# A change to a kernel

A Trainium2 kernel in raw Bass. Each change is traced through the code before it is run; then its result is given, and at the end why.

## The inputs

From the reference program:

~~~python
kernel_name = 'mk_xattn_ffn_d1_seqx_r8_71bc03'
~~~

The reference program's inputs, by name, type and shape:

~~~text
x: float32 [16, 128, 128]
ctx_1024: float32 [16, 128, 128]
L0_xattn_Wq: float32 [8, 64]
L0_xattn_bq: float32 [64]
L0_xattn_Wk: float32 [8, 64]
L0_xattn_bk: float32 [64]
L0_xattn_Wv: float32 [8, 64]
L0_xattn_bv: float32 [64]
L0_xattn_Wo: float32 [1024, 128]
L0_xattn_bo: float32 [128]
L0_ffn_router_w: float32 [128, 8]
L0_ffn_wv: float32 [8, 128, 512]
L0_ffn_sv: float32 [8, 1, 512]
L0_ffn_w: float32 [8, 128, 512]
L0_ffn_s: float32 [8, 1, 512]
L0_ffn_w1: float32 [8, 512, 128]
L0_ffn_s1: float32 [8, 1, 128]
~~~

## The kernel

This version passes the check below. Parts that the changes do not touch are left out, as marked.

~~~python
from contextlib import ExitStack
import concourse.bass as bass
from concourse import mybir
ALU = mybir.AluOpType
ACT = mybir.ActivationFunctionType
AX_X = mybir.AxisListType.X
F32 = mybir.dt.float32
I32 = mybir.dt.int32
P = 128
NT = 16
G = 4
NG = NT // G
H = 16
HD = 8
DK = 64
QW = (HD + 1) * H
E = 8
F = 512
FC = F // P
TOP = 2
ROWW = P + 2
TOKENS = NT * P
REGION = TOKENS + P
TILES = (TOP * TOKENS + E * (P - 1)) // P
SPARE = TOP * G
assert SPARE >= TILES - TOP * TOKENS // P
ROWS = E * REGION + SPARE * P
NOWHERE = 1 << 20
XB = 6
EPS = 1e-5
SCALE = DK ** -0.5
def xattn_moe_kernel(nc, x, ctx, Wq, bq, Wk, bk, Wv, bv, Wo, bo, router_w, wv, sv, w, s, w1, s1, out):
    stack = ExitStack()
    with stack:
        def sb(name, shape, dt=F32):
            return stack.enter_context(nc.sbuf_tensor(name, shape, dt))
        def sem(name):
            return stack.enter_context(nc.semaphore(name))
        bank = [stack.enter_context(nc.psum_tensor(f"bank{i}", [P, 512], F32)) for i in range(8)]
        routed = nc.dram_tensor("routed", [ROWS, ROWW], F32, kind="Internal").ap()
        expert_out = nc.dram_tensor("expert_out", [TOP * TOKENS, P], F32, kind="Internal").ap()
        ident = sb("ident", [P, P])
        ones = sb("ones", [P, P])
        before = sb("before", [P, P])
# ... lines 45 to 47 left out
        pause_dve, pause_act = sb("pause_dve", [P, 1]), sb("pause_act", [P, 1])
# ... lines 49 to 61 left out
        bv_rep = sb("bv_rep", [P, P])
        wv_diag = sb("wv_diag", [P, HD * (P + H)])
        wo_sb = sb("wo_sb", [P, HD, P])
# ... lines 65 to 69 left out
        router = sb("router", [P, E])
# ... lines 71 to 74 left out
        x2 = sb("x2", [P, NT, P])
# ... lines 76 to 83 left out
        qk = sb("qk", [P, 2, HD, H * H])
        neg_max = sb("neg_max", [P, 2, H])
        shifted = sb("shifted", [P, 2, H, H])
        probs = sb("probs", [P, 2, H, H])
        rowsum = sb("rowsum", [P, 2, H])
        rowinv = sb("rowinv", [P, 2, H])
        pv = sb("pv", [P, 2, H * HD, H])
        z0 = sb("z0", [P, 2, P])
        z = sb("z", [P, 2, P])
        zT = sb("zT", [P, 2, P])
        stats2 = sb("stats2", [P, G, 6])
        mv2 = sb("mv2", [P, G, 2])
        vtmp2 = sb("vtmp2", [P, G])
        rstd2 = sb("rstd2", [P, G])
        shift2 = sb("shift2", [P, G])
        rows = sb("rows", [P, G, TOP, ROWW])
        dest = sb("dest", [P, NT, TOP])
        gates = sb("gates", [P, TOP, G])
        rows_i = rows[:, :, :, :].bitcast(I32)
        xn2 = sb("xn2", [P, G, P])
        xn2T = sb("xn2T", [P, G, P])
        r1 = sb("r1", [P, G])
        r2 = sb("r2", [P, G, E])
        r3 = sb("r3", [P, G, E])
# ... lines 108 to 132 left out
        w1_sb = sb("w1_sb", [P, E * F])
        sv_rows = sb("sv_rows", [E * FC, P])
        sv_col = sb("sv_col", [P, E * FC])
# ... lines 136 to 142 left out
        hidT = x_flat[:, 0:2 * F].rearrange("p (b n) -> p b n", b=2)
        yo = x_flat[:, 2 * F:2 * F + XB * P].rearrange("p (b n) -> p b n", b=XB)
        xs_i = xs[:, :, :].bitcast(I32)
        got = pv[:, :, :, :].rearrange("p a (q m) g -> p (a q) (m g)", q=2)
        fin = qk[:, :, :, :].rearrange("p a (q i) s -> p (a q) (i s)", q=2)
        ld_small, ld_wo, ld_bo, ld_router, ld_sv = (sem(n) for n in (
            "ld_small", "ld_wo", "ld_bo", "ld_router", "ld_sv"))
        ld_x = [sem(f"ld_x{g}") for g in range(NG)]
        ld_ctx = [sem(f"ld_ctx{g}") for g in range(NG)]
        ld_wv, ld_wg, ld_gs, ld_w1, ld_s1 = (sem(n) for n in ("ld_wv", "ld_wg", "ld_gs", "ld_w1", "ld_s1"))
        pool_set = sem("pool_set")
        setup_pe, setup_dve, setup_step = sem("setup_pe"), sem("setup_dve"), sem("setup_step")
# ... lines 155 to 157 left out
        bias_ready, xb_ready, ctx_turned = sem("bias_ready"), sem("xb_ready"), sem("ctx_turned")
        xn_ready, xnT_psum, xnT_ready = sem("xn_ready"), sem("xnT_psum"), sem("xnT_ready")
        q_psum, q_ready, qk_ready = sem("q_psum"), sem("q_ready"), sem("qk_ready")
        s_psum, max_ready, s_shifted = sem("s_psum"), sem("max_ready"), sem("s_shifted")
        p_ready, sum_ready, inv_ready = sem("p_ready"), sem("sum_ready"), sem("inv_ready")
        pv_ready, z0_ready, z_ready = sem("pv_ready"), sem("z0_ready"), sem("z_ready")
        zT_psum, zT_ready, o_psum, x2_ready = (sem(n) for n in ("zT_psum", "zT_ready", "o_psum", "x2_ready"))
        sv_ready = sem("sv_ready")
        st2_ready, w1_scaled, g_scaled = sem("st2_ready"), sem("w1_scaled"), sem("g_scaled")
        mv2_ready, eps2_ready, rstd2_ready, shift2_ready = (
            sem(n) for n in ("mv2_ready", "eps2_ready", "rstd2_ready", "shift2_ready"))
        xn2_ready, carry_ready, meta_ready = sem("xn2_ready"), sem("carry_ready"), sem("meta_ready")
        rows_ready, xn2T_psum, xn2T_ready, logits_psum = (
            sem(n) for n in ("rows_ready", "xn2T_psum", "xn2T_ready", "logits_psum"))
        logits_shifted, logits_exp, picked_ready, rank_psum, pos_ready = (
            sem(n) for n in ("logits_shifted", "logits_exp", "picked_ready", "rank_psum", "pos_ready"))
        route_step = sem("route_step")
        scattered = sem("scattered")
# ... lines 176 to 186 left out
        POOL_SET = 16
        AHEAD = 2
        NORM, LOGITS, PLACES = 7, 8, 9
        SENDS = {9: 2, 10: 2, 11: 2, 12: 2}
        assert sum(SENDS.values()) == G * TOP
        def tile_at(g, j, lag):
            t = g * G + (AHEAD + j - lag)
            if isinstance(t, int) and not 0 <= t < NT:
                return None
            return t, (AHEAD + j - lag) % 2
        def group_at(g, j, lag):
            if (AHEAD + j - lag) % G:
                return None
            n = g + (AHEAD + j - lag) // G
            return None if isinstance(n, int) and not 0 <= n < NG else (n,)
        def second_on(t):
            return not isinstance(t, int) or t >= 2
        def first_on(t):
            return not isinstance(t, int) or t >= 1
        def attention_steps(eng, step):
            for g in (-1, 0):
                for j in range(G):
                    step(g, j)
            with eng.Fori(1, NG - 1) as g:
                for j in range(G):
                    step(g, j)
            for g in (NG - 1, NG):
                for j in range(G):
                    step(g, j)
        SENT = 16 * G * TOP
        full = (TILES - 3) // XB
        assert TILES - 3 == full * XB
        def ffn_steps(eng, step):
            for k in range(-3, XB):
                step(0, k)
            with eng.Fori(1, full) as i:
                for k in range(XB):
                    step(i, k)
            for k in range(3):
                step(full, k)
        def ffn_tile(i, k, ahead):
            c = 1 + k + ahead
            if isinstance(i, int) and not 0 <= i * XB + c < TILES:
                return None
            return i * XB + c, c, i
        def uses(i, c):
            return i + (c // XB + 1)
        with nc.Block() as block:
            @block.sync
            def _(sp):
# ... lines 237 to 256 left out
                def load(i, c):
                    if not (isinstance(i, int) and i == 0):
                        sp.wait_ge(y_sent[c], 16 * i)
                    r0 = sp.value_load(row_off[0:1, bass.ds(i * XB + c, 1)], min_val=0, max_val=ROWS - P)
                    sp.dma_start(xs[:, c, :], routed[bass.ds(r0, P), :]).then_inc(xs_loaded[c], 16)
# ... lines 262 to 269 left out
                for b in range(XB):
                    sp.wait_ge(y_sent[b], 16 * len(range(b, TILES, XB)))
                pairs = expert_out.rearrange("(t p k) d -> p t (k d)", p=P, k=TOP)
                for g in range(NG):
                    sp.dma_start(got[:, g, :].rearrange("p (t n) -> p t n", t=G),
                                 pairs[:, G * g:G * g + G, :]).then_inc(got_rows[g], 16)
                for g in range(NG):
                    sp.wait_ge(fin_ready, g + 1)
                    sp.dma_start(out.rearrange("t p d -> p t d")[:, G * g:G * g + G, :],
                                 x2[:, G * g:G * g + G, :]).then_inc(stored, 16)
                sp.wait_ge(stored, 16 * NG)
            @block.gpsimd
# ... lines 282 to 284 left out
                def built(ins):
                    steps[0] += 1
                    ins.then_inc(pool_set, 1)
                    pool.wait_ge(pool_set, steps[0])
# ... lines 289 to 315 left out
                def spare_tile(n):
                    r0 = E * REGION + n * P
                    pool.dma_start(routed[r0:r0 + P, :], pad_rows[:, :]).then_inc(scattered, 16)
# ... lines 319 to 324 left out
                def step(g, j):
                    if a := group_at(g, j, NORM):
                        n, = a
                        pool.wait_ge(mv2_ready, n * G + G)
                        pool.tensor_tensor(vtmp2[:, :], mv2[:, :, 1], eps[:, 0:G], ALU.add).then_inc(eps2_ready, 1)
                        pool.wait_ge(eps2_ready, n + 1)
                        pool.tensor_tensor(rstd2[:, :], vtmp2[:, :], minus_half[:, 0:G], ALU.pow).then_inc(rstd2_ready, 1)
                    if a := tile_at(g, j, 1):
                        t, b = a
                        if isinstance(t, int) and t == 0:
                            pool.wait_ge(bias_ready, 1)
                            pool.tensor_tensor(xb[:, :, :], x_sb[:, :, :],
                                               out_bias[:, :].unsqueeze(1).to_broadcast([P, NT, P]),
                                               ALU.add).then_inc(xb_ready, 1)
                            pool.wait_ge(ctx_turned, NG)
                        pool.wait_ge(p_ready, t + 1)
                        if second_on(t):
                            pool.wait_ge(z0_ready, t - 1)
                        pool.tensor_tensor(
                            pv[:, b, :, :].rearrange("p (h i) g -> p h i g", h=H),
                            probs[:, b, :, :].unsqueeze(2).to_broadcast([P, H, HD, H]),
                            ctx_ig[:, t, :, :].unsqueeze(1).to_broadcast([P, H, HD, H]), ALU.mult).then_inc(pv_ready, 1)
                    if isinstance(g, int) and g <= 0:
                        spare_tile((g + 1) * G + j)
                    sent = 0
                    for lag, many in SENDS.items():
                        if a := group_at(g, j, lag):
                            n, = a
                            if sent == 0:
                                pool.wait_ge(rows_ready, (n + 2) * TOP)
                                pool.wait_ge(meta_ready, (n + 1) * 2)
                                pool.wait_ge(pos_ready, n + 2)
                            for m in range(sent, sent + many):
                                pool.indirect_dma_start(
                                    out=routed[:, :],
                                    out_offset=bass.IndirectOffsetOnAxis(ap=pos[:, m // TOP, m % TOP:m % TOP + 1], axis=0),
                                    in_=rows[:, m // TOP, m % TOP, :], in_offset=None,
                                    bounds_check=last_row).then_inc(scattered, 16)
                        sent += many
# ... lines 364 to 373 left out
            def _(act):
# ... lines 375 to 386 left out
                def turn(g):
                    at = slice(g * G, g * G + G)
                    act.wait_ge(ld_ctx[g], 16)
                    nc.scalar.copy(ctx_ig[:, at, :, :],
                                   ctx_sb[:, at, :].rearrange("p t (h i) -> p t i h", h=H)).then_inc(ctx_turned, 1)
                turn(0)
                def step(g, j):
# ... lines 394 to 415 left out
                    if a := tile_at(g, j, 1):
                        t, b = a
                        act.wait_ge(s_shifted, t + 1)
                        if second_on(t):
                            act.wait_ge(pv_ready, t - 1)
                            act.wait_ge(sum_ready, t - 1)
                        nc.scalar.activation(probs[:, b, :, :], shifted[:, b, :, :], ACT.Exp).then_inc(p_ready, 1)
                    if a := group_at(g, j, LOGITS):
                        n, = a
                        act.wait_ge(logits_shifted, n + 1)
                        nc.scalar.activation(r3[:, :, :], r2[:, :, :], ACT.Exp).then_inc(logits_exp, 1)
                    if a := tile_at(g, j, 4):
# ... lines 428 to 431 left out
                        for c in range(2):
                            chunk = w1_sb[:, bass.ds((t * 2 + c) * P, P)]
                            nc.scalar.activation(chunk, chunk, ACT.Copy, scale=sv_col[:, bass.ds(t * 2 + c, 1)]).then_inc(w1_scaled, 1)
                    if a := tile_at(g, j, 2):
                        t, b = a
                        act.wait_ge(zT_psum, t + 1)
                        if second_on(t):
                            act.wait_ge(o_psum, t - 1)
                        nc.scalar.copy(zT[:, b, :], bank[4][:, 0:P]).then_inc(zT_ready, 1)
                    if a := tile_at(g, j, 2):
                        t, b = a
                        act.wait_ge(o_psum, t + 1)
                        nc.scalar.copy(x2[:, t, :], bank[5][:, 0:P]).then_inc(x2_ready, 1)
                    if a := group_at(g, j, PLACES):
                        n, = a
                        act.wait_ge(xn2_ready, n * G + G)
                        act.wait_ge(scattered, (n + 1) * SENT)
                        for k in range(TOP):
                            nc.scalar.copy(rows[:, :, k, 0:P], xn2[:, :, :]).then_inc(rows_ready, 1)
                    if a := group_at(g, j, NORM):
                        n, = a
                        act.wait_ge(shift2_ready, n + 1)
                        act.wait_ge(rows_ready, (n + 1) * TOP)
                        act.wait_ge(xn2T_psum, n + 1)
                        for m in range(G):
                            t = n * G + m
                            nc.scalar.activation(xn2[:, m, :], x2[:, t, :], ACT.Identity, scale=rstd2[:, m:m + 1],
                                                 bias=shift2[:, m:m + 1]).then_inc(xn2_ready, 1)
                        act.wait_ge(xn2T_psum, n + 2)
                        act.wait_ge(logits_psum, n + 1)
                        nc.scalar.copy(xn2T[:, :, :].rearrange("p t n -> p (t n)"), bank[6][:, :]).then_inc(xn2T_ready, 1)
                attention_steps(act, step)
                nc.scalar.activation(pause_act[:, :], eps[:, 0:1], ACT.Gelu_apprx_tanh)
                act.wait_ge(table_ready, 1)
# ... lines 466 to 490 left out
            def _(pe):
# ... lines 492 to 496 left out
                nc.tensor.transpose(bank[0][0:DK, 16:17 + HD], k9[:, :], ident[0:HD + 1, 0:HD + 1])
                nc.tensor.transpose(bank[0][:, 32:33 + HD], v9[:, :], ident[0:HD + 1, 0:HD + 1]).then_inc(setup_pe, 1)
                pe.wait_ge(setup_dve, 1)
                nc.tensor.matmul(bank[1][:, 0:HD + 1], qT_rep[:, :, :].rearrange("p h i -> p (h i)"), kT[:, :],
                                 start=True, stop=True)
                nc.tensor.matmul(bank[1][:, 16:17 + HD], bq_rep[:, :], kT[:, :], start=True, stop=True).then_inc(setup_pe, 1)
                pe.wait_ge(setup_dve, 4)
                def output_projection():
                    pe.wait_ge(ld_sv, 16)
                    nc.tensor.transpose(bank[6][:, 0:E * FC], sv_rows[:, :], ident[0:E * FC, 0:E * FC])
                    pe.wait_ge(ld_wo, 16)
                    for c in range(HD):
                        nc.tensor.matmul(bank[4][:, 0:P], wv_diag[:, c * P:c * P + P], wo_sb[:, c, :],
                                         start=(c == 0), stop=(c == HD - 1))
                    for c in range(HD):
                        mm = nc.tensor.matmul(bank[5][:, 0:P], bv_rep[:, :], wo_sb[:, c, :],
                                              start=(c == 0), stop=(c == HD - 1))
                    mm.then_inc(setup_pe, 1)
                def step(g, j):
                    if a := tile_at(g, j, -1):
                        t, b = a
# ... lines 518 to 524 left out
                    if a := tile_at(g, j, -2):
                        t, b = a
                        pe.wait_ge(xn_ready, t + 1)
                        if first_on(t):
                            pe.wait_ge(xnT_ready, t)
                        nc.tensor.transpose(bank[0][:, 0:P], xn[:, b, :], ident[:, :]).then_inc(xnT_psum, 1)
                    if isinstance(g, int) and (g, j) == (-1, 1):
                        output_projection()
                    if a := group_at(g, j, LOGITS):
                        n, = a
                        pe.wait_ge(xn2T_ready, n + 2)
                        pe.wait_ge(pos_ready, n + 1)
                        for m in range(G):
                            mm = nc.tensor.matmul(bank[7][:, m * E:m * E + E], xn2T[:, m, :], router[:, :],
                                                  start=True, stop=True)
                        mm.then_inc(logits_psum, 1)
                    if a := tile_at(g, j, 0):
                        t, b = a
                        pe.wait_ge(qk_ready, t + 1)
# ... lines 544 to 547 left out
                        for i in range(HD):
                            mm = nc.tensor.matmul(bank[2 + b][:, 0:H * H], ident[:, :], qk[:, b, i, :],
                                                  start=False, stop=(i == HD - 1))
                        mm.then_inc(s_psum, 1)
                    if a := group_at(g, j, PLACES):
                        n, = a
                        pe.wait_ge(picked_ready, n + 1)
                        rank = bank[7][:, 64:64 + G * E]
                        flat = picked[:, :, :].rearrange("p t e -> p (t e)")
# ... lines 557 to 569 left out
                    if a := tile_at(g, j, 2):
# ... lines 571 to 574 left out
                        if first_on(t):
                            pe.wait_ge(x2_ready, t)
                        nc.tensor.matmul(bank[5][:, 0:P], zT[:, b, :], o_proj[:, :], start=True, stop=False)
                        nc.tensor.matmul(bank[5][:, 0:P], ident[:, :], xb[:, t, :], start=False, stop=True).then_inc(o_psum, 1)
                    if a := group_at(g, j, NORM):
                        n, = a
                        pe.wait_ge(xn2T_ready, n + 1)
                        for m in range(G):
                            pe.wait_ge(xn2_ready, n * G + (m + 1))
                            mm = nc.tensor.transpose(bank[6][:, m * P:m * P + P], xn2[:, m, :], ident[:, :])
                        mm.then_inc(xn2T_psum, 1)
                pe.wait_ge(ld_router, 16)
                attention_steps(pe, step)
                pe.wait_ge(carry_ready, NG)
                nc.tensor.matmul(bank[6][:, 0:E], ones[:, :], carry[:, :], start=True, stop=True).then_inc(counts_psum, 1)
                pe.wait_ge(table_ready, 1)
                pe.wait_ge(w1_scaled, E * FC)
# ... lines 592 to 631 left out
            def _(dve):
                v = nc.vector
                chain = [0]
                def small(ins):
                    chain[0] += 1
                    ins.then_inc(setup_step, 1)
                    dve.wait_ge(setup_step, chain[0])
# ... lines 639 to 653 left out
                def statistics(g):
                    dve.wait_ge(ld_x[g], 16)
                    for t in range(g * G, g * G + G):
                        v.bn_stats(stats[:, t, :], x_sb[:, t, :]).then_inc(ln1_stats, 1)
                    for t in range(g * G, g * G + G):
                        dve.wait_ge(ln1_stats, t + 1)
                        v.bn_aggr(mv[:, t, :], stats[:, t, :]).then_inc(ln1_mv, 1)
                def shifts(g):
                    at = slice(g * G, g * G + G)
                    dve.wait_ge(ln1_rstd, g + 1)
                    dve.wait_ge(ln1_mv, g * G + G)
                    v.scalar_tensor_tensor(shift[:, at], mv[:, at, 0], -1.0, rstd[:, at], ALU.mult, ALU.mult).then_inc(ln1_shift, 1)
# ... lines 666 to 678 left out
                def output_projection():
                    dve.wait_ge(setup_pe, 3)
                    dve.wait_ge(ld_bo, 16)
                    v.tensor_tensor(out_bias[:, :], bank[5][:, 0:P], bo_b[:, :], ALU.add).then_inc(bias_ready, 1)
                    v.tensor_copy(o_proj[:, :], bank[4][:, 0:P]).then_inc(setup_dve, 1)
                    v.tensor_copy(sv_col[:, :], bank[6][:, 0:E * FC]).then_inc(sv_ready, 1)
                CHAIN = 21
                def step(g, j):
                    done = [0]
                    def routed_step(n, ins):
                        done[0] += 1
                        ins.then_inc(route_step, 1)
                        dve.wait_ge(route_step, n * CHAIN + done[0])
                    def wide(x):
                        return x.unsqueeze(2).to_broadcast([P, G, E])
                    if a := tile_at(g, j, 0):
                        t, b = a
                        if isinstance(t, int) and t < G:
                            dve.wait_ge(ctx_turned, min(t * G + 1, NG))
                        dve.wait_ge(q_ready, t + 1)
                        if second_on(t):
                            dve.wait_ge(s_psum, t - 1)
                        v.tensor_tensor(qk[:, b, :, :].rearrange("p i (h g) -> p i h g", h=H),
                                        q_sb[:, b, 0:HD, :].unsqueeze(3).to_broadcast([P, HD, H, H]),
                                        ctx_ig[:, t, :, :].unsqueeze(2).to_broadcast([P, HD, H, H]),
                                        ALU.mult).then_inc(qk_ready, 1)
                        if isinstance(t, int) and t == 0:
                            output_projection()
                    if a := tile_at(g, j, 1):
                        t, b = a
                        dve.wait_ge(s_psum, t + 1)
                        scores = bank[2 + b][:, 0:H * H].rearrange("p (h g) -> p h g", h=H)
                        v.tensor_reduce(neg_max[:, b, :], scores, AX_X, ALU.max, negate=True).then_inc(max_ready, 1)
                        dve.wait_ge(max_ready, t + 1)
                        if second_on(t):
                            dve.wait_ge(p_ready, t - 1)
                        v.tensor_tensor(shifted[:, b, :, :], scores,
                                        neg_max[:, b, :].unsqueeze(2).to_broadcast([P, H, H]), ALU.add).then_inc(s_shifted, 1)
                    def best_expert(n, k):
                        gate = gates[:, k, :]
                        routed_step(n, v.tensor_reduce(gate, route_p[:, :, :], AX_X, ALU.max))
                        routed_step(n, v.tensor_tensor(eq[:, :, :], route_p[:, :, :], wide(gate), ALU.is_equal))
                        routed_step(n, v.tensor_tensor(eq[:, :, :], eq[:, :, :], rev[:, :, :], ALU.mult))
                        routed_step(n, v.tensor_reduce(best[:, :], eq[:, :, :], AX_X, ALU.max))
                        routed_step(n, v.tensor_tensor(pick[:, k, :, :], rev[:, :, :], wide(best[:, :]), ALU.is_equal))
                    if a := group_at(g, j, LOGITS):
                        n, = a
                        dve.wait_ge(logits_psum, n + 2)
                        logits = bank[7][:, 0:G * E].rearrange("p (t e) -> p t e", t=G)
                        routed_step(n, v.tensor_reduce(r1[:, :], logits, AX_X, ALU.max, negate=True))
                        v.tensor_tensor(r2[:, :, :], logits, wide(r1[:, :]), ALU.add).then_inc(logits_shifted, 1)
                    if a := group_at(g, j, PLACES):
                        n, = a
# ... lines 732 to 734 left out
                        best_expert(n, 1)
                        v.tensor_tensor(picked[:, :, :], pick[:, 0, :, :], pick[:, 1, :, :], ALU.add).then_inc(picked_ready, 1)
                    if a := tile_at(g, j, 2):
                        t, b = a
                        dve.wait_ge(pv_ready, t + 1)
                        v.tensor_reduce(z0[:, b, :], pv[:, b, :, :], AX_X, ALU.add).then_inc(z0_ready, 1)
                    if a := tile_at(g, j, 1):
                        t, b = a
                        dve.wait_ge(p_ready, t + 1)
                        v.tensor_reduce(rowsum[:, b, :], probs[:, b, :, :], AX_X, ALU.add).then_inc(sum_ready, 1)
                        dve.wait_ge(sum_ready, t + 1)
                        v.reciprocal(rowinv[:, b, :], rowsum[:, b, :]).then_inc(inv_ready, 1)
                    if a := tile_at(g, j, 2):
                        t, b = a
                        dve.wait_ge(z0_ready, t + 1)
                        dve.wait_ge(inv_ready, t + 1)
                        if second_on(t):
                            dve.wait_ge(zT_psum, t - 1)
                        v.tensor_tensor(z[:, b, :].rearrange("p (h i) -> p h i", h=H),
                                        z0[:, b, :].rearrange("p (h i) -> p h i", h=H),
                                        rowinv[:, b, :].unsqueeze(2).to_broadcast([P, H, HD]), ALU.mult).then_inc(z_ready, 1)
                    if a := group_at(g, j, NORM):
                        n, = a
                        dve.wait_ge(rstd2_ready, n + 1)
                        v.scalar_tensor_tensor(shift2[:, :], mv2[:, :, 0], -1.0, rstd2[:, :],
                                               ALU.mult, ALU.mult).then_inc(shift2_ready, 1)
                    if a := tile_at(g, j, 3):
                        t, b = a
                        dve.wait_ge(x2_ready, t + 1)
                        m = (AHEAD + j - 3) % G
                        v.bn_stats(stats2[:, m, :], x2[:, t, :]).then_inc(st2_ready, 1)
                        dve.wait_ge(st2_ready, t + 1)
                        v.memset(pause_dve[:, :], 0.0)
                        v.bn_aggr(mv2[:, m, :], stats2[:, m, :]).then_inc(mv2_ready, 1)
                    if a := group_at(g, j, LOGITS):
                        n, = a
                        done[0] = 1
# ... lines 772 to 776 left out
                    if a := group_at(g, j, PLACES):
                        n, = a
                        done[0] = 15
                        dve.wait_ge(rank_psum, n + 1)
                        dve.wait_ge(scattered, (n + 1) * SENT)
                        v.tensor_copy(rows_i[:, :, :, P], dest[:, bass.ds(n * G, G), :]).then_inc(meta_ready, 1)
                        v.tensor_copy(rows[:, :, :, P + 1].rearrange("p t k -> p k t"), gates[:, :, :]).then_inc(meta_ready, 1)
                        rank = bank[7][:, 64:64 + G * E].rearrange("p (t e) -> p t e", t=G)
                        routed_step(n, v.tensor_tensor(slot[:, :, :], rank, region0[:, :, :], ALU.add))
                        for k in range(TOP):
# ... lines 787 to 795 left out
                def table(ins):
                    tab[0] += 1
                    ins.then_inc(table_step, 1)
                    dve.wait_ge(table_step, tab[0])
# ... lines 800 to 820 left out
                def ffn(i, k):
# ... lines 822 to 829 left out
                    if a := ffn_tile(i, k, -1):
# ... lines 831 to 833 left out
                        v.scalar_tensor_tensor(yo[:, c % XB, :], bank[6][:, 0:P], xs[:, c % XB, P + 1:P + 2],
                                               s1_sb[:, bass.ds(off, P)], ALU.mult, ALU.mult).then_inc(yo_ready, 1)
                ffn_steps(dve, ffn)
                for g in range(NG):
                    dve.wait_ge(got_rows[g], 16)
                    two = got[:, g, :].rearrange("p (t k d) -> p t k d", t=G, k=TOP)
                    part = fin[:, g, 0:G * P].rearrange("p (t d) -> p t d", t=G)
                    v.tensor_tensor(part, two[:, :, 0, :], two[:, :, 1, :], ALU.add).then_inc(pair_sum, 1)
                    dve.wait_ge(pair_sum, g + 1)
                    at = x2[:, G * g:G * g + G, :]
                    v.tensor_tensor(at, at, part, ALU.add).then_inc(fin_ready, 1)
_INS = ['x', 'ctx_1024', 'L0_xattn_Wq', 'L0_xattn_bq', 'L0_xattn_Wk', 'L0_xattn_bk', 'L0_xattn_Wv', 'L0_xattn_bv',
        'L0_xattn_Wo', 'L0_xattn_bo', 'L0_ffn_router_w', 'L0_ffn_wv', 'L0_ffn_sv', 'L0_ffn_w', 'L0_ffn_s',
        'L0_ffn_w1', 'L0_ffn_s1']
_OUTS = [((16, 128, 128), 'float32')]
def kernel(**inputs):
# ... lines 850 to 855 left out
    for name in _INS:
        a = _np.ascontiguousarray(inputs[name])
        arrays[f"in_{name}_dram"] = a
        args.append(nc.dram_tensor(f"in_{name}_dram", a.shape, _mybir.dt.from_np(a.dtype), kind="ExternalInput").ap())
    for i, (shape, dtype) in enumerate(_OUTS):
        dt = _mybir.dt.from_np(_np.dtype(dtype))
        args.append(nc.dram_tensor(f"out_{i}_dram", shape, dt, kind="ExternalOutput").ap())
    xattn_moe_kernel(nc, *args)
    r = _run(nc, [arrays], core_ids=[0])
    got = tuple(r.results[0][f"out_{i}_dram"] for i in range(len(_OUTS)))
    return got[0]
~~~

## The check

Each version is built for the chip and then run in the instruction-level simulator with its race detector on. The run must end, and the outputs must be finite and agree with the reference within bounds. A version can fail by a data race, a semaphore race, a deadlock, NaN or inf, wrong values, a read of memory that it has not written, or a refusal by the build. The simulator fills memory that was never written with NaN and refuses most reads of bytes that still belong to an earlier tile.

## Change 1, to the kernel above

~~~diff
--- before.py
+++ after.py
@@ -84,11 +84,10 @@
         qk = sb("qk", [P, 2, HD, H * H])
         neg_max = sb("neg_max", [P, 2, H])
         shifted = sb("shifted", [P, 2, H, H])
-        probs = sb("probs", [P, 2, H, H])
-        rowsum = sb("rowsum", [P, 2, H])
+        sums_in = sb("sums_in", [P, 2, P + H, H])
         rowinv = sb("rowinv", [P, 2, H])
-        pv = sb("pv", [P, 2, H * HD, H])
-        z0 = sb("z0", [P, 2, P])
+        pv, probs = sums_in[:, :, 0:P, :], sums_in[:, :, P:P + H, :]
+        z0 = sb("z0", [P, 2, P + H])
         z = sb("z", [P, 2, P])
         zT = sb("zT", [P, 2, P])
         stats2 = sb("stats2", [P, G, 6])
@@ -143,7 +142,8 @@
         hidT = x_flat[:, 0:2 * F].rearrange("p (b n) -> p b n", b=2)
         yo = x_flat[:, 2 * F:2 * F + XB * P].rearrange("p (b n) -> p b n", b=XB)
         xs_i = xs[:, :, :].bitcast(I32)
-        got = pv[:, :, :, :].rearrange("p a (q m) g -> p (a q) (m g)", q=2)
+        got = [sums_in[:, g // 2, (g % 2) * (P // 2):(g % 2 + 1) * (P // 2), :].rearrange("p m g -> p (m g)")
+               for g in range(NG)]
         fin = qk[:, :, :, :].rearrange("p a (q i) s -> p (a q) (i s)", q=2)
         ld_small, ld_wo, ld_bo, ld_router, ld_sv = (sem(n) for n in (
             "ld_small", "ld_wo", "ld_bo", "ld_router", "ld_sv"))
@@ -159,7 +159,7 @@
         xn_ready, xnT_psum, xnT_ready = sem("xn_ready"), sem("xnT_psum"), sem("xnT_ready")
         q_psum, q_ready, qk_ready = sem("q_psum"), sem("q_ready"), sem("qk_ready")
         s_psum, max_ready, s_shifted = sem("s_psum"), sem("max_ready"), sem("s_shifted")
-        p_ready, sum_ready, inv_ready = sem("p_ready"), sem("sum_ready"), sem("inv_ready")
+        p_ready, inv_ready = sem("p_ready"), sem("inv_ready")
         pv_ready, z0_ready, z_ready = sem("pv_ready"), sem("z0_ready"), sem("z_ready")
         zT_psum, zT_ready, o_psum, x2_ready = (sem(n) for n in ("zT_psum", "zT_ready", "o_psum", "x2_ready"))
         sv_ready = sem("sv_ready")
@@ -271,7 +271,7 @@
                     sp.wait_ge(y_sent[b], 16 * len(range(b, TILES, XB)))
                 pairs = expert_out.rearrange("(t p k) d -> p t (k d)", p=P, k=TOP)
                 for g in range(NG):
-                    sp.dma_start(got[:, g, :].rearrange("p (t n) -> p t n", t=G),
+                    sp.dma_start(got[g].rearrange("p (t n) -> p t n", t=G),
                                  pairs[:, G * g:G * g + G, :]).then_inc(got_rows[g], 16)
                 for g in range(NG):
                     sp.wait_ge(fin_ready, g + 1)
@@ -417,37 +417,8 @@
                         t, b = a
                         act.wait_ge(s_shifted, t + 1)
                         if second_on(t):
-                            act.wait_ge(pv_ready, t - 1)
-                            act.wait_ge(sum_ready, t - 1)
+                            act.wait_ge(z0_ready, t - 1)
                         nc.scalar.activation(probs[:, b, :, :], shifted[:, b, :, :], ACT.Exp).then_inc(p_ready, 1)
-                    if a := group_at(g, j, LOGITS):
-                        n, = a
-                        act.wait_ge(logits_shifted, n + 1)
-                        nc.scalar.activation(r3[:, :, :], r2[:, :, :], ACT.Exp).then_inc(logits_exp, 1)
-                    if a := tile_at(g, j, 4):
-                        t, b = a
-                        if isinstance(t, int) and t == 0:
-                            act.wait_ge(ld_w1, 16)
-                            act.wait_ge(sv_ready, 1)
-                        for c in range(2):
-                            chunk = w1_sb[:, bass.ds((t * 2 + c) * P, P)]
-                            nc.scalar.activation(chunk, chunk, ACT.Copy, scale=sv_col[:, bass.ds(t * 2 + c, 1)]).then_inc(w1_scaled, 1)
-                    if a := tile_at(g, j, 2):
-                        t, b = a
-                        act.wait_ge(zT_psum, t + 1)
-                        if second_on(t):
-                            act.wait_ge(o_psum, t - 1)
-                        nc.scalar.copy(zT[:, b, :], bank[4][:, 0:P]).then_inc(zT_ready, 1)
-                    if a := tile_at(g, j, 2):
-                        t, b = a
-                        act.wait_ge(o_psum, t + 1)
-                        nc.scalar.copy(x2[:, t, :], bank[5][:, 0:P]).then_inc(x2_ready, 1)
-                    if a := group_at(g, j, PLACES):
-                        n, = a
-                        act.wait_ge(xn2_ready, n * G + G)
-                        act.wait_ge(scattered, (n + 1) * SENT)
-                        for k in range(TOP):
-                            nc.scalar.copy(rows[:, :, k, 0:P], xn2[:, :, :]).then_inc(rows_ready, 1)
                     if a := group_at(g, j, NORM):
                         n, = a
                         act.wait_ge(shift2_ready, n + 1)
@@ -457,9 +428,42 @@
                             t = n * G + m
                             nc.scalar.activation(xn2[:, m, :], x2[:, t, :], ACT.Identity, scale=rstd2[:, m:m + 1],
                                                  bias=shift2[:, m:m + 1]).then_inc(xn2_ready, 1)
+                    if a := group_at(g, j, LOGITS):
+                        n, = a
+                        act.wait_ge(logits_shifted, n + 1)
+                        nc.scalar.activation(r3[:, :, :], r2[:, :, :], ACT.Exp).then_inc(logits_exp, 1)
+                    if a := tile_at(g, j, 4):
+                        t, b = a
+                        if isinstance(t, int) and t == 0:
+                            act.wait_ge(ld_w1, 16)
+                            act.wait_ge(sv_ready, 1)
+                        for c in range(2):
+                            chunk = w1_sb[:, bass.ds((t * 2 + c) * P, P)]
+                            nc.scalar.activation(chunk, chunk, ACT.Copy, scale=sv_col[:, bass.ds(t * 2 + c, 1)]).then_inc(w1_scaled, 1)
+                    if a := group_at(g, j, NORM):
+                        n, = a
                         act.wait_ge(xn2T_psum, n + 2)
                         act.wait_ge(logits_psum, n + 1)
                         nc.scalar.copy(xn2T[:, :, :].rearrange("p t n -> p (t n)"), bank[6][:, :]).then_inc(xn2T_ready, 1)
+                    if a := tile_at(g, j, 2):
+                        t, b = a
+                        act.wait_ge(zT_psum, t + 1)
+                        if second_on(t):
+                            act.wait_ge(o_psum, t - 1)
+                        nc.scalar.copy(zT[:, b, :], bank[4][:, 0:P]).then_inc(zT_ready, 1)
+                    if a := tile_at(g, j, 2):
+                        t, b = a
+                        act.wait_ge(o_psum, t + 1)
+                        nc.scalar.copy(x2[:, t, :], bank[5][:, 0:P]).then_inc(x2_ready, 1)
+                    if a := group_at(g, j, PLACES):
+                        n, = a
+                        act.wait_ge(xn2_ready, n * G + G)
+                        act.wait_ge(scattered, (n + 1) * SENT)
+                        for k in range(TOP):
+                            nc.scalar.copy(rows[:, :, k, 0:P], xn2[:, :, :]).then_inc(rows_ready, 1)
+                        nc.scalar.copy(rows_i[:, :, :, P], dest[:, bass.ds(n * G, G), :]).then_inc(meta_ready, 1)
+                        act.wait_ge(picked_ready, n + 1)
+                        nc.scalar.copy(rows[:, :, :, P + 1].rearrange("p t k -> p k t"), gates[:, :, :]).then_inc(meta_ready, 1)
                 attention_steps(act, step)
                 nc.scalar.activation(pause_act[:, :], eps[:, 0:1], ACT.Gelu_apprx_tanh)
                 act.wait_ge(table_ready, 1)
@@ -500,18 +504,18 @@
                 nc.tensor.matmul(bank[1][:, 0:HD + 1], qT_rep[:, :, :].rearrange("p h i -> p (h i)"), kT[:, :],
                                  start=True, stop=True)
                 nc.tensor.matmul(bank[1][:, 16:17 + HD], bq_rep[:, :], kT[:, :], start=True, stop=True).then_inc(setup_pe, 1)
+                pe.wait_ge(setup_dve, 2)
+                pe.wait_ge(ld_sv, 16)
+                nc.tensor.transpose(bank[6][:, 0:E * FC], sv_rows[:, :], ident[0:E * FC, 0:E * FC])
+                pe.wait_ge(ld_wo, 16)
+                for c in range(HD):
+                    nc.tensor.matmul(bank[4][:, 0:P], wv_diag[:, c * P:c * P + P], wo_sb[:, c, :],
+                                     start=(c == 0), stop=(c == HD - 1))
+                for c in range(HD):
+                    mm = nc.tensor.matmul(bank[5][:, 0:P], bv_rep[:, :], wo_sb[:, c, :],
+                                          start=(c == 0), stop=(c == HD - 1))
+                mm.then_inc(setup_pe, 1)
                 pe.wait_ge(setup_dve, 4)
-                def output_projection():
-                    pe.wait_ge(ld_sv, 16)
-                    nc.tensor.transpose(bank[6][:, 0:E * FC], sv_rows[:, :], ident[0:E * FC, 0:E * FC])
-                    pe.wait_ge(ld_wo, 16)
-                    for c in range(HD):
-                        nc.tensor.matmul(bank[4][:, 0:P], wv_diag[:, c * P:c * P + P], wo_sb[:, c, :],
-                                         start=(c == 0), stop=(c == HD - 1))
-                    for c in range(HD):
-                        mm = nc.tensor.matmul(bank[5][:, 0:P], bv_rep[:, :], wo_sb[:, c, :],
-                                              start=(c == 0), stop=(c == HD - 1))
-                    mm.then_inc(setup_pe, 1)
                 def step(g, j):
                     if a := tile_at(g, j, -1):
                         t, b = a
@@ -528,16 +532,6 @@
                         if first_on(t):
                             pe.wait_ge(xnT_ready, t)
                         nc.tensor.transpose(bank[0][:, 0:P], xn[:, b, :], ident[:, :]).then_inc(xnT_psum, 1)
-                    if isinstance(g, int) and (g, j) == (-1, 1):
-                        output_projection()
-                    if a := group_at(g, j, LOGITS):
-                        n, = a
-                        pe.wait_ge(xn2T_ready, n + 2)
-                        pe.wait_ge(pos_ready, n + 1)
-                        for m in range(G):
-                            mm = nc.tensor.matmul(bank[7][:, m * E:m * E + E], xn2T[:, m, :], router[:, :],
-                                                  start=True, stop=True)
-                        mm.then_inc(logits_psum, 1)
                     if a := tile_at(g, j, 0):
                         t, b = a
                         pe.wait_ge(qk_ready, t + 1)
@@ -549,6 +543,13 @@
                             mm = nc.tensor.matmul(bank[2 + b][:, 0:H * H], ident[:, :], qk[:, b, i, :],
                                                   start=False, stop=(i == HD - 1))
                         mm.then_inc(s_psum, 1)
+                    if a := group_at(g, j, NORM):
+                        n, = a
+                        pe.wait_ge(xn2T_ready, n + 1)
+                        for m in range(G):
+                            pe.wait_ge(xn2_ready, n * G + (m + 1))
+                            mm = nc.tensor.transpose(bank[6][:, m * P:m * P + P], xn2[:, m, :], ident[:, :])
+                        mm.then_inc(xn2T_psum, 1)
                     if a := group_at(g, j, PLACES):
                         n, = a
                         pe.wait_ge(picked_ready, n + 1)
@@ -578,11 +579,12 @@
                         nc.tensor.matmul(bank[5][:, 0:P], ident[:, :], xb[:, t, :], start=False, stop=True).then_inc(o_psum, 1)
                     if a := group_at(g, j, NORM):
                         n, = a
-                        pe.wait_ge(xn2T_ready, n + 1)
+                        pe.wait_ge(xn2T_ready, n + 2)
+                        pe.wait_ge(pos_ready, n + 1)
                         for m in range(G):
-                            pe.wait_ge(xn2_ready, n * G + (m + 1))
-                            mm = nc.tensor.transpose(bank[6][:, m * P:m * P + P], xn2[:, m, :], ident[:, :])
-                        mm.then_inc(xn2T_psum, 1)
+                            mm = nc.tensor.matmul(bank[7][:, m * E:m * E + E], xn2T[:, m, :], router[:, :],
+                                                  start=True, stop=True)
+                        mm.then_inc(logits_psum, 1)
                 pe.wait_ge(ld_router, 16)
                 attention_steps(pe, step)
                 pe.wait_ge(carry_ready, NG)
@@ -682,6 +684,7 @@
                     v.tensor_tensor(out_bias[:, :], bank[5][:, 0:P], bo_b[:, :], ALU.add).then_inc(bias_ready, 1)
                     v.tensor_copy(o_proj[:, :], bank[4][:, 0:P]).then_inc(setup_dve, 1)
                     v.tensor_copy(sv_col[:, :], bank[6][:, 0:E * FC]).then_inc(sv_ready, 1)
+                output_projection()
                 CHAIN = 21
                 def step(g, j):
                     done = [0]
@@ -693,8 +696,8 @@
                         return x.unsqueeze(2).to_broadcast([P, G, E])
                     if a := tile_at(g, j, 0):
                         t, b = a
-                        if isinstance(t, int) and t < G:
-                            dve.wait_ge(ctx_turned, min(t * G + 1, NG))
+                        if isinstance(t, int) and t in (0, G):
+                            dve.wait_ge(ctx_turned, 1 if t == 0 else NG)
                         dve.wait_ge(q_ready, t + 1)
                         if second_on(t):
                             dve.wait_ge(s_psum, t - 1)
@@ -702,13 +705,18 @@
                                         q_sb[:, b, 0:HD, :].unsqueeze(3).to_broadcast([P, HD, H, H]),
                                         ctx_ig[:, t, :, :].unsqueeze(2).to_broadcast([P, HD, H, H]),
                                         ALU.mult).then_inc(qk_ready, 1)
-                        if isinstance(t, int) and t == 0:
-                            output_projection()
                     if a := tile_at(g, j, 1):
                         t, b = a
                         dve.wait_ge(s_psum, t + 1)
                         scores = bank[2 + b][:, 0:H * H].rearrange("p (h g) -> p h g", h=H)
                         v.tensor_reduce(neg_max[:, b, :], scores, AX_X, ALU.max, negate=True).then_inc(max_ready, 1)
+                    if a := tile_at(g, j, 3):
+                        t, b = a
+                        dve.wait_ge(x2_ready, t + 1)
+                        m = (AHEAD + j - 3) % G
+                        v.bn_stats(stats2[:, m, :], x2[:, t, :]).then_inc(st2_ready, 1)
+                    if a := tile_at(g, j, 1):
+                        t, b = a
                         dve.wait_ge(max_ready, t + 1)
                         if second_on(t):
                             dve.wait_ge(p_ready, t - 1)
@@ -721,6 +729,17 @@
                         routed_step(n, v.tensor_tensor(eq[:, :, :], eq[:, :, :], rev[:, :, :], ALU.mult))
                         routed_step(n, v.tensor_reduce(best[:, :], eq[:, :, :], AX_X, ALU.max))
                         routed_step(n, v.tensor_tensor(pick[:, k, :, :], rev[:, :, :], wide(best[:, :]), ALU.is_equal))
+                    if a := tile_at(g, j, 3):
+                        t, b = a
+                        m = (AHEAD + j - 3) % G
+                        dve.wait_ge(st2_ready, t + 1)
+                        v.memset(pause_dve[:, :], 0.0)
+                        v.bn_aggr(mv2[:, m, :], stats2[:, m, :]).then_inc(mv2_ready, 1)
+                    if a := group_at(g, j, NORM):
+                        n, = a
+                        dve.wait_ge(rstd2_ready, n + 1)
+                        v.scalar_tensor_tensor(shift2[:, :], mv2[:, :, 0], -1.0, rstd2[:, :],
+                                               ALU.mult, ALU.mult).then_inc(shift2_ready, 1)
                     if a := group_at(g, j, LOGITS):
                         n, = a
                         dve.wait_ge(logits_psum, n + 2)
@@ -737,35 +756,15 @@
                     if a := tile_at(g, j, 2):
                         t, b = a
                         dve.wait_ge(pv_ready, t + 1)
-                        v.tensor_reduce(z0[:, b, :], pv[:, b, :, :], AX_X, ALU.add).then_inc(z0_ready, 1)
-                    if a := tile_at(g, j, 1):
-                        t, b = a
-                        dve.wait_ge(p_ready, t + 1)
-                        v.tensor_reduce(rowsum[:, b, :], probs[:, b, :, :], AX_X, ALU.add).then_inc(sum_ready, 1)
-                        dve.wait_ge(sum_ready, t + 1)
-                        v.reciprocal(rowinv[:, b, :], rowsum[:, b, :]).then_inc(inv_ready, 1)
-                    if a := tile_at(g, j, 2):
-                        t, b = a
+                        v.tensor_reduce(z0[:, b, :], sums_in[:, b, :, :], AX_X, ALU.add).then_inc(z0_ready, 1)
                         dve.wait_ge(z0_ready, t + 1)
+                        v.reciprocal(rowinv[:, b, :], z0[:, b, P:P + H]).then_inc(inv_ready, 1)
                         dve.wait_ge(inv_ready, t + 1)
                         if second_on(t):
                             dve.wait_ge(zT_psum, t - 1)
                         v.tensor_tensor(z[:, b, :].rearrange("p (h i) -> p h i", h=H),
-                                        z0[:, b, :].rearrange("p (h i) -> p h i", h=H),
+                                        z0[:, b, 0:P].rearrange("p (h i) -> p h i", h=H),
                                         rowinv[:, b, :].unsqueeze(2).to_broadcast([P, H, HD]), ALU.mult).then_inc(z_ready, 1)
-                    if a := group_at(g, j, NORM):
-                        n, = a
-                        dve.wait_ge(rstd2_ready, n + 1)
-                        v.scalar_tensor_tensor(shift2[:, :], mv2[:, :, 0], -1.0, rstd2[:, :],
-                                               ALU.mult, ALU.mult).then_inc(shift2_ready, 1)
-                    if a := tile_at(g, j, 3):
-                        t, b = a
-                        dve.wait_ge(x2_ready, t + 1)
-                        m = (AHEAD + j - 3) % G
-                        v.bn_stats(stats2[:, m, :], x2[:, t, :]).then_inc(st2_ready, 1)
-                        dve.wait_ge(st2_ready, t + 1)
-                        v.memset(pause_dve[:, :], 0.0)
-                        v.bn_aggr(mv2[:, m, :], stats2[:, m, :]).then_inc(mv2_ready, 1)
                     if a := group_at(g, j, LOGITS):
                         n, = a
                         done[0] = 1
@@ -779,8 +778,6 @@
                         done[0] = 15
                         dve.wait_ge(rank_psum, n + 1)
                         dve.wait_ge(scattered, (n + 1) * SENT)
-                        v.tensor_copy(rows_i[:, :, :, P], dest[:, bass.ds(n * G, G), :]).then_inc(meta_ready, 1)
-                        v.tensor_copy(rows[:, :, :, P + 1].rearrange("p t k -> p k t"), gates[:, :, :]).then_inc(meta_ready, 1)
                         rank = bank[7][:, 64:64 + G * E].rearrange("p (t e) -> p t e", t=G)
                         routed_step(n, v.tensor_tensor(slot[:, :, :], rank, region0[:, :, :], ALU.add))
                         for k in range(TOP):
@@ -836,7 +833,7 @@
                 ffn_steps(dve, ffn)
                 for g in range(NG):
                     dve.wait_ge(got_rows[g], 16)
-                    two = got[:, g, :].rearrange("p (t k d) -> p t k d", t=G, k=TOP)
+                    two = got[g].rearrange("p (t k d) -> p t k d", t=G, k=TOP)
                     part = fin[:, g, 0:G * P].rearrange("p (t d) -> p t d", t=G)
                     v.tensor_tensor(part, two[:, :, 0, :], two[:, :, 1, :], ALU.add).then_inc(pair_sum, 1)
                     dve.wait_ge(pair_sum, g + 1)
~~~

### Trace

1. Hunks in order.
 - Buffers: `probs` and `pv` become slices of `sums_in` [P, 2, 144, 16]. `rowsum` becomes columns 128:144 of `z0`. `got` becomes a list of four slices.
 - Semaphore `sum_ready` goes. The SP load uses `got[g]`.
 - ACT: the Exp guard becomes `z0_ready`. The NORM block splits and its xn2 half moves up. The PLACES block gains the two meta copies.
 - PE setup: the output projection runs before the steps, behind `setup_dve` 2 (banks 4, 5, 6).
 - PE steps: the xn2 transposes (bank 6) move up, and the logits (bank 7) move from lag 8 to the end of lag 7.
 - DVE: `output_projection()` is called before the steps, and the `ctx_turned` waits thin out. `bn_stats` and `bn_aggr` (lag 3) move before the softmax shift and before the routing. `shift2` moves after `bn_aggr`. One reduce covers both sums, and the meta copies leave.

2. Merged buffer. Per partition, `probs` and `pv` were 2·16·16 and 2·128·16 floats; the sum 2·144·16 is unchanged, and `rowsum`'s 2·16 floats move into `z0`. `got[g]` for g=3 is `sums_in[:, 1, 64:128, :]`, 64·16 = 1024 floats, which is G·TOP·P. The slice stays clear of the probs rows. The shapes close.

3. Exp guard. For tile t=2, slot 0, ACT waits `z0_ready` ≥ 1. That reduce reads all of `sums_in[:, 0]` for tile 0, after DVE waited `pv_ready` ≥ 1, which is incremented by Pool's read of probs tile 0. Both former readers are covered. The reduce for tile t waits `pv_ready` t+1, and Pool waited `p_ready` t+1 before it, so the probs rows are written too. The reciprocal waits `z0_ready` t+1, and z waits `inv_ready`. Closed.

4. PE setup. `setup_dve` 2 replaces 4 in front of the reads of `wv_diag` and `bv_rep`. Their writers are in left-out lines, so whether 2 suffices cannot be read off. DVE's call waits `setup_pe` 3, which PE now posts without needing DVE's later work. The old PE code waited for 4 before producing what the o_proj copy reads, so the four increments precede that copy. No cycle is visible.

5. Meta copies on ACT. Does ACT overwrite `rows` while scatters read it? `act.wait_ge(scattered, (n + 1) * SENT)` stands before them, as it did on DVE. `gates` is read after `picked_ready` n+1, and each gate write was waited for by `routed_step`. The next group's gate writes follow an Exp on ACT (`logits_exp`), later in ACT's program than this copy; the Trainium skill gives ScalarE a strict FIFO queue. Pool's `meta_ready` count stays two per group. The outputs are SBUF operands, so the PSUM narrow-write rules do not arise. The code that fills `dest` is left out.

6. Lags by hand. With s = 4g + j + 2, a tile block of lag L handles tile s−L, and group n is met at s = 4n + lag. NORM for n=0 is s=7, i.e. g=1, j=1: (2+1−7)= −4, n = 1−1 = 0. LOGITS is s=8, PLACES s=9. At s=7, `tile_at(g, j, 3)` gives t = 4 + (2+1−3) = 4, with m = 0.

7. Does the moved `bn_aggr` meet `shift2`? In the old DVE order at s=7, `dve.wait_ge(rstd2_ready, n + 1)` and the `shift2` op reading `mv2[:, :, 0]` came first; only then did lag 3 write `mv2[:, 0, :]` for tile 4. In the new order, `v.bn_aggr(mv2[:, m, :], stats2[:, m, :])` for tile 4, m=0, is issued before the NORM block. Group 0 owns tiles 0 to 3, whose last aggregate (tile 3, m=3) was at s=6. So slot 0 holds tile 4's mean when `shift2` for group 0 reads it.

8. What about Pool? At s=7 it does `pool.wait_ge(mv2_ready, n * G + G)`, i.e. ≥ 4, then reads `mv2[:, :, 1]` into `vtmp2`. The fourth increment comes at s=6, so Pool may read from then on. Does DVE wait for that read before writing `mv2[:, 0, :]`? Its printed waits ahead of the write in s=7 are:
 - `q_ready` 8
 - `s_psum` 6 and 7
 - `x2_ready` 5
 - `max_ready` 7
 - `p_ready` 5
 - `st2_ready` 5

 The last DVE wait on Pool was `pv_ready` 5 (tile 4) at s=6, which Pool posts in its step 5, before its NORM block of step 7. The other producers (PE, ACT) reach those counts with no need of `eps2_ready` or `rstd2_ready` for group 0. `rstd2_ready` is waited for only afterwards. Nothing orders Pool's read with DVE's write.

9. Other trips. n=1: s=11, tile 8, m=0, the same. n=2: s=15, tile 12, the same. n=3: s=19, tile 16 is out of range, so the last group escapes.

10. Does a deadlock come earlier? At s=7 Pool needs only `mv2_ready` 4, already posted. DVE then passes `rstd2_ready` 1, and ACT's xn2 follows. PE transposes, ACT copies xn2T, then zT; PE's o projection follows, then the logits with `xn2T_ready` n+2 and `pos_ready` n+1. ACT's `picked_ready` wait at s=9 depends on DVE's work of s=9 ahead of any wait on the meta copies. Bank 7's logits for n at 4n+7 follow the positions of n−1 (4n+5), guarded by `pos_ready`. No cycle appears in the printed lines.

11. Weighing. The first fault is the unordered pair on `mv2[:, 0, :]`: Pool's variance read for group 0 against DVE's aggregate of tile 4. No wait covers it. The same move makes `shift2` take the wrong mean on every schedule, giving finite wrong values, but those would show only at the final comparison, while the race detector meets the pair during the run. The unseen `setup_dve` count is a lesser doubt. The forecast is a data race on `mv2`.

Verdict before the run: it fails with a data race (chance of passing: 4 in 100).

### Result

The version failed with a data race.

~~~text
RaceCondition: Single-core race (core 0)
WRITE(mv2) without proper synchronization with prior op READ(mv2) which is Pool instruction #45, but this WRITE is only synchronized with Pool instructions through #42.
Prior Instruction I-494 :  PL TensorTensor wait:S[mv2_ready]>=4 out=[dt.float32@vtmp2_set:[[4, 128], [1, 4]]] in=[dt.float32@mv2_set+1:[[8, 128], [2, 4]], dt.float32@eps_set:[[16, 128], [1, 4]]] op=AluOpType.add  update:S[eps2_ready]++1
Current Instruction I-3212 : DVE BNStatsAggregate out=[dt.float32@mv2_set:[[8, 128], [1, 2]]] in=[dt.float32@stats2_set:[[24, 128], [1, 6]]]  update:S[mv2_ready]++1
~~~

## Trying a fix

Step 8 found this race: I-494 is Pool's read of `mv2[:, :, 1]` for group 0, instruction 45; I-3212 is DVE's moved `bn_aggr`, synchronized only through Pool's 42. Step 7's wrong mean has the same cure: `shift2`, with its `rstd2_ready` wait, goes first.

~~~diff
--- before.py
+++ after.py
@@ -730,4 +730,9 @@
                         routed_step(n, v.tensor_reduce(best[:, :], eq[:, :, :], AX_X, ALU.max))
                         routed_step(n, v.tensor_tensor(pick[:, k, :, :], rev[:, :, :], wide(best[:, :]), ALU.is_equal))
+                    if a := group_at(g, j, NORM):
+                        n, = a
+                        dve.wait_ge(rstd2_ready, n + 1)
+                        v.scalar_tensor_tensor(shift2[:, :], mv2[:, :, 0], -1.0, rstd2[:, :],
+                                               ALU.mult, ALU.mult).then_inc(shift2_ready, 1)
                     if a := tile_at(g, j, 3):
                         t, b = a
@@ -736,9 +741,4 @@
                         v.memset(pause_dve[:, :], 0.0)
                         v.bn_aggr(mv2[:, m, :], stats2[:, m, :]).then_inc(mv2_ready, 1)
-                    if a := group_at(g, j, NORM):
-                        n, = a
-                        dve.wait_ge(rstd2_ready, n + 1)
-                        v.scalar_tensor_tensor(shift2[:, :], mv2[:, :, 0], -1.0, rstd2[:, :],
-                                               ALU.mult, ALU.mult).then_inc(shift2_ready, 1)
                     if a := group_at(g, j, LOGITS):
                         n, = a
~~~

`rstd2_ready` n+1 follows Pool's read through `eps2_ready`, so the later aggregate is ordered, and `shift2` reads its own group's means. Pool needs only `mv2_ready` 4n+4, posted one step earlier, so the swap closes no cycle. No count or space changes. What remains is a second fault hidden behind this one, in the earlier PE setup with its unseen `setup_dve` writers or in ACT's read of `dest`; that risk is moderate. Chance of passing: 86 in 100.

The patched version failed with a data race.

~~~text
RaceCondition: Single-core race (core 0)
WRITE(mv2) without proper synchronization with prior op READ(mv2) which is DVE instruction #100, but this WRITE is only synchronized with DVE instructions through #98.
Prior Instruction I-3211 : DVE TensorScalarPtr wait:S[rstd2_ready]>=R[DVE_DVE_attention_steps_fori_3139_i_snap_3142] out=[dt.float32@shift2_set:[[4, 128], [1, 4]]] in=[dt.float32@mv2_set:[[8, 128], [2, 4]], -1, dt.float32@rstd2_set:[[4, 128], [1, 4]]] op0=AluOpType.mult reverse0=False op1=AluOpType.mult reverse1=False apply_transpose=False is_tensor_scalar_addr=False is_scalar_tensor_tensor=True is_tensor_tensor_scan=False negate_second_output=False  update:S[shift2_ready]++1
Current Instruction I-3214 : DVE BNStatsAggregate out=[dt.float32@mv2_set:[[8, 128], [1, 2]]] in=[dt.float32@stats2_set:[[24, 128], [1, 6]]]  update:S[mv2_ready]++1
~~~

### A second try, on top of the first

The first fault is gone; the first patch fell short. Both accesses are now DVE's: I-3211, instruction 100, is `shift2` reading `mv2`, and I-3214 is `bn_aggr` writing it, synchronized only through 98. Counting back, `shifted` is 99 and `bn_stats` 98, the last that `st2_ready` counts. The kernel before the change issued `shift2`, then `bn_stats`, then waited for `st2_ready`, so that wait also covered the read. Change 1 moved `bn_stats` ahead of the softmax shift, and the swap alone left `shift2` behind it. The memset has no increment to wait on. A repair can wait for `shift2` itself: `shift2_ready` n+1, which only this instruction increments. The NORM block suits it, being reached once per group. Other slots' aggregates come in later steps, after further waits.

~~~diff
--- before.py
+++ after.py
@@ -735,4 +735,5 @@
                         v.scalar_tensor_tensor(shift2[:, :], mv2[:, :, 0], -1.0, rstd2[:, :],
                                                ALU.mult, ALU.mult).then_inc(shift2_ready, 1)
+                        dve.wait_ge(shift2_ready, n + 1)
                     if a := tile_at(g, j, 3):
                         t, b = a
~~~

The wait counts the completion of instruction 100, so the following `bn_aggr` is ordered after its read. The count is one per group from zero, as in ACT's own wait, and DVE posts it before waiting, so no deadlock follows. The last group meets it harmlessly. The remaining risk is a later fault still hidden, in steps 8 and 9: the earlier logits on bank 7 or the meta copies on ACT, whose neighbours are partly left out. Chance of passing: 86 in 100.

The patched version passed the check.

The run confirms that `shift2` and its read of `mv2` are now ordered before the aggregate; the patched version was not run on a chip. The added wait orders just the pair that the second message named, so the patch cures the fault. It gives up one part of the change, `bn_aggr` ahead of `shift2`, and the overlap of that aggregate with the wait for `rstd2_ready`. The early `bn_stats` stays.

## Why change 1 failed

In the passing kernel the NORM block stood first. Its `dve.wait_ge(rstd2_ready, n + 1)` protected the write from Pool's read. The rule, from the Trainium skill's overview, is that engines run in parallel and are ordered only through semaphores. The second run adds that the check also asks for a wait or an explicit drain between a compute instruction's read and a later compute overwrite on one engine. A chip could be harmed (not run): besides the race, DVE's order lets `shift2` take tile 4's mean for tile 0.

The trace in hindsight. One claim goes too far: steps 7 and 11 take it as certain, "on every schedule", that `shift2` reads tile 4's mean. DVE has no wait on that `bn_aggr` before `shift2`, since `rstd2_ready` 1 needs only `mv2_ready` 4, and the Trainium skill's VectorE page says that a same-engine read after a write with no semaphore can be stale. The wrong mean is therefore possible but not assured. Step 11 also errs in saying that this fault would show only at the final comparison: the second run shows that the race detector checks pairs on one engine too, and no wait orders this write and read of `mv2[:, 0, 0]`.

Step 8 decided the case by listing DVE's waits before the tile 4 aggregate. Its claim about the other producers rests partly on left-out ACT and PE lines, and the message bears it out.

No step noted that moving `bn_stats` forward also took away the cover that the DVE wait for `st2_ready` gave to the read by `shift2` ahead of `bn_aggr`. The first try's swap met that.

Step 4 left `setup_dve` 2 open, and step 5 relies on left-out lines for `dest` and the first gate write. The patched version keeps those edits and passes, which settles them for the check only.

To carry over. When a block that overwrites a reused buffer such as `mv2` is moved ahead of another block, check whether the passed block held the wait proving that other engines' reads were done, and whether it reads the buffer itself. When moving it back, check that a wait still covers its own engine's read before the overwrite.
